# A change to a kernel

A Trainium2 kernel in raw Bass. Each change is traced through the code before it is run; then its result is given, and at the end why.

## The inputs

The reference program's inputs, by name, type and shape:

~~~text
x: float32 [4, 256, 128]
ctx_512: float32 [4, 256, 64]
L0_attn_in_w_cls: float32 [384, 128]
L0_attn_in_b_cls: float32 [384]
L0_attn_out_w_cls: float32 [128, 128]
L0_attn_out_b_cls: float32 [128]
L0_attn_in_w_loc: float32 [384, 128]
L0_attn_in_b_loc: float32 [384]
L0_attn_out_w_loc: float32 [128, 128]
L0_attn_out_b_loc: float32 [128]
L0_xattn_Wk: float32 [128, 128]
L0_xattn_bk: float32 [128]
L0_xattn_Wq: float32 [128, 128]
L0_xattn_bq: float32 [128]
L0_xattn_Wv: float32 [128, 128]
L0_xattn_bv: float32 [128]
L0_xattn_Wck: float32 [64, 128]
L0_xattn_bck: float32 [128]
L0_xattn_Wcq: float32 [128, 128]
L0_xattn_bcq: float32 [128]
L0_xattn_Wcv: float32 [64, 128]
L0_xattn_bcv: float32 [128]
L0_xattn_Wp: float32 [128, 128]
L0_xattn_bp: float32 [128]
L0_ffn_norm_weight: float32 [128]
L0_ffn_router_weight: float32 [16, 128]
L0_ffn_router_bias: float32 [16]
L0_ffn_fc1_weight: float32 [16, 512, 128]
L0_ffn_fc1_bias: float32 [16, 512]
L0_ffn_fc2_weight: float32 [16, 128, 512]
L0_ffn_fc2_bias: float32 [16, 128]
L1_attn_w_ln_z: float32 [128, 128]
L1_attn_b_ln_z: float32 [128]
L1_attn_w_dt: float32 [128, 128]
L1_attn_b_dt: float32 [128]
L1_attn_w_y: float32 [128, 128]
L1_attn_b_y: float32 [128]
L1_attn_w_yact: float32 [128, 128]
L1_attn_b_yact: float32 [128]
L1_attn_h0: float32 [128]
L1_attn_w_fc: float32 [512, 128]
L1_attn_b_fc: float32 [512]
L1_attn_w_fcact: float32 [512, 128]
L1_attn_b_fcact: float32 [512]
L1_attn_w_out: float32 [128, 512]
L1_attn_b_out: float32 [128]
L1_attn_g_sio: float32 [128]
L1_attn_g_ffn: float32 [128]
L1_xattn_Wq: float32 [128, 128]
L1_xattn_bq: float32 [128]
L1_xattn_Wk: float32 [64, 128]
L1_xattn_bk: float32 [128]
L1_xattn_Wv: float32 [64, 128]
L1_xattn_bv: float32 [128]
L1_xattn_Wo: float32 [128, 128]
L1_xattn_bo: float32 [128]
L1_ffn_Wr: float32 [128, 8]
L1_ffn_W1: float32 [8, 128, 192]
L1_ffn_W2: float32 [8, 192, 128]
L1_ffn_W3: float32 [8, 128, 192]
~~~

## The kernel

This version passes the check below. Parts that the changes do not touch are left out, as marked.

~~~python
import concourse.bass as bass
from concourse import mybir
from collections import namedtuple
from contextlib import ExitStack
F32 = mybir.dt.float32
BF16 = mybir.dt.bfloat16
U32 = mybir.dt.uint32
ALU = mybir.AluOpType
ACT = mybir.ActivationFunctionType
AX = mybir.AxisListType
BATCH, SEQ, D = 4, 256, 128
CTX_D = 64
HEADS, HD = 16, 8
WIN = 16
P = 128
TILES = BATCH * SEQ // P
TOK = BATCH * SEQ
QT = SEQ // P
E0, F0 = 16, 512
CAP = TOK // E0
PAIRS = E0 // 2
FT = F0 // P
# ... lines 23 to 27 left out
TAKEN = -3e38
# ... lines 29 to 42 left out
HALF = HEADS // 2
# ... lines 44 to 47 left out
LW = P + WIN
# ... lines 49 to 69 left out
def memory(nc, ctx):
# ... lines 71 to 76 left out
    m.dve_done, m.dve_count = ctx.enter_context(nc.semaphore("dve_done")), [0]
    def sb(name, shape, dt=F32):
        return ctx.enter_context(nc.sbuf_tensor(name, shape, dt))
    m.sb = sb
    m.bank = [ctx.enter_context(nc.psum_tensor(f"bank{i}", [P, 512], F32)) for i in range(8)]
# ... lines 82 to 89 left out
    m.xT = [sb(f"xT{i}", [P, TOK]) for i in range(2)]
    m.ctxT = sb("ctxT", [CTX_D, TOK])
    m.xres = sb("xres", [P, TILES, D])
# ... lines 93 to 104 left out
    m.ident = sb("ident", [P, P])
    m.identb = sb("identb", [P, P], BF16)
# ... lines 107 to 111 left out
    m.qk32 = [sb(f"qk32_{i}", [P, 2 * SEQ]) for i in range(2)]
# ... lines 113 to 119 left out
    m.hid = sb("hid", [P, 2, 512])
# ... lines 121 to 135 left out
def row(m, name):
    return m.rows[:, ROWS.index(name), :]
# ... lines 138 to 149 left out
def chain(engine, sem, count=None):
    count = [0] if count is None else count
    def link(ins):
        count[0] += 1
        ins.then_inc(sem, 1)
        engine.wait_ge(sem, count[0])
    return link
class ClassToken:
    def __init__(self, nc, m, dram, ctx):
        self.nc, self.m, self.dram = nc, m, dram
        def sem(n):
            m.stage_sems.append(nc.alloc_semaphore("pre_" + n))
            return m.stage_sems[-1]
        sb = lambda n, s, d=F32: ctx.enter_context(nc.sbuf_tensor("pre_" + n, s, d))
        self.in_w, self.in_x, self.in_c, self.in_rows, self.in_res = sem("in_w"), sem("in_x"), sem("in_c"), sem("in_rows"), sem("in_res")
        self.act_count = [0]
        self.const, self.achain, self.halves, self.rest = sem("const"), sem("achain"), sem("halves"), sem("rest")
# ... lines 167 to 169 left out
        self.uses = [(slot, "cls", i) for i, slot in enumerate(S_CLS[2:])]
# ... lines 171 to 182 left out
    def sync(self, sp, slot):
        m, dram = self.m, self.dram
# ... lines 185 to 197 left out
        if slot in S_LOADS:
# ... lines 199 to 210 left out
    def gpsimd(self, pool, slot):
# ... lines 212 to 223 left out
        def select(t, keep, fill, base, cm, pattern):
            step(g.affine_select(out=t, in_=t, compare_op=keep, fill=fill, base=base,
                                 pattern=pattern, channel_multiplier=cm))
# ... lines 227 to 259 left out
    def tensor(self, pe, slot):
        m, t, B = self.m, self.nc.tensor, self.m.bank
# ... lines 262 to 265 left out
        if slot == S_CLS[0]:
            t.matmul(B[3][:, 0:BATCH], w128(m, "cls_q"), m.xT[0][:, 0:TOK:SEQ], start=True, stop=True).then_inc(self.s_q, 1)
# ... lines 268 to 273 left out
        if slot == S_CLS[1]:
            pe.wait_ge(self.const, self.constants)
            pe.wait_ge(self.s_ke, 2)
            pe.wait_ge(self.s_qe, 1)
            for b in range(BATCH):
                t.matmul(B[3 + b // 2][0:HEADS, (b % 2) * SEQ:(b % 2 + 1) * SEQ], self.qblk[:, b, :],
                         self.kc[:, b * SEQ:(b + 1) * SEQ], start=True, stop=True).then_inc(self.s_sc, 1)
            pe.wait_ge(self.s_ve, 2)
        if slot == S_CLS[2]:
            pe.wait_ge(self.halves, len(H128) + len(H64))
            pe.wait_ge(self.m1_read, self.m1_no["cls", 0])
# ... lines 285 to 288 left out
            ins.then_inc(self.m1_full, 1)
        if slot == S_CLS[3]:
            pe.wait_ge(self.m1_read, self.m1_no["cls", 1])
# ... lines 292 to 295 left out
            ins.then_inc(self.m1_full, 1)
        if slot == S_CLS[4]:
            pe.wait_ge(self.m1_read, self.m1_no["cls", 2])
# ... lines 299 to 301 left out
            ins.then_inc(self.m1_full, 1)
    def scalar(self, act, slot):
        m, s, B = self.m, self.nc.scalar, self.m.bank
        link = chain(act, self.achain, self.act_count)
# ... lines 306 to 308 left out
        if slot == S_CLS[0] + 1:
            act.wait_ge(self.s_q, 1)
            link(s.activation(self.q4[:, :], B[3][:, 0:BATCH], ACT.Identity, bias=scol(m, "cls_q"), scale=SCALE))
            for c in range(2):
                act.wait_ge(self.s_k, c + 1)
                s.activation(self.kc[:, 512 * c:512 * c + 512], B[c][:, :], ACT.Identity,
                             bias=col(m, "cls_k")).then_inc(self.s_ke, 1)
        if slot == S_CLS[1] + 5:
            act.wait_ge(self.s_nm, 1)
            for b in range(BATCH):
                link(s.activation(self.pc[:, b, :], B[3 + b // 2][0:HEADS, (b % 2) * SEQ:(b % 2 + 1) * SEQ], ACT.Exp,
                                  bias=self.negm[:, b:b + 1], accum_out=self.den[:, b:b + 1]))
            s.copy(self.rd[:, :], self.den[:, :]).then_inc(self.s_ex, 1)
    def vector(self, dve, slot):
        m, v, B = self.m, self.nc.vector, self.m.bank
        link = chain(dve, m.dve_done, m.dve_count)
# ... lines 325 to 330 left out
        if slot == S_CLS[0] + 1:
            for name in H128[2:]:
                v.tensor_copy(half_dim_head(h128(m, name)), dim_half_head(w128(m, name))).then_inc(self.halves, 1)
            dve.wait_ge(self.const, 8)
            dve.wait_ge(self.achain, 2)
            v.tensor_tensor(self.qblk[:, :, :], self.hmask[:, :].unsqueeze(1).broadcast_to([P, BATCH, HEADS]),
                            self.q4[:, :].unsqueeze(2).broadcast_to([P, BATCH, HEADS]), ALU.mult).then_inc(self.s_qe, 1)
            dve.wait_ge(self.in_rows, 16)
            for c in range(2):
                dve.wait_ge(self.s_v, 4 * c + 4)
                v.tensor_tensor(self.vc[:, 4 * c:4 * c + 4, :], B[2 + 3 * c][:, :].rearrange("p (t e) -> p t e", e=D),
                                row(m, "cls_v").unsqueeze(1).broadcast_to([P, 4, D]), ALU.add).then_inc(self.s_ve, 1)
# ... lines 343 to 351 left out
        if slot == S_CLS[1] + 6:
            dve.wait_ge(self.s_ex, 1)
            link(v.reciprocal(self.negm[:, :], self.rd[:, :]))
            v.tensor_tensor(self.pc[:, :, :], self.pc[:, :, :], self.negm[:, :].unsqueeze(2).broadcast_to([HEADS, BATCH, SEQ]),
                            ALU.mult).then_inc(self.s_pn, 1)
        if slot == S_CLS[2] + 1:
            dve.wait_ge(self.m1_full, self.m1_no["cls", 0] + 1)
            v.tensor_copy(self.pcT[:, :, :], B[7][:, 0:TILES * HEADS].rearrange("p (t h) -> p t h", h=HEADS)).then_inc(self.m1_read, 1)
        if slot == S_CLS[3] + 1:
            dve.wait_ge(self.m1_full, self.m1_no["cls", 1] + 1)
            v.tensor_tensor(self.cx[:, :, :], B[7][:, 0:BATCH * HEADS].rearrange("p (b h) -> p b h", h=HEADS),
                            self.hmask[:, :].unsqueeze(1).broadcast_to([P, BATCH, HEADS]), ALU.mult).then_inc(self.m1_read, 1)
            dve.wait_ge(self.m1_read, self.m1_no["cls", 1] + 1)
            v.tensor_reduce(self.cc[:, :], self.cx[:, :, :], AX.X, ALU.add).then_inc(self.s_cxe, 1)
        if slot == S_CLS[4] + 1:
            dve.wait_ge(self.m1_full, self.m1_no["cls", 2] + 1)
            v.tensor_tensor(m.cls_z[:, :, :], B[7][0:1, :].rearrange("p (b d) -> p b d", d=D),
                            m.x[0][0:1, 0:TILES:QT, :], ALU.add).then_inc(self.m1_read, 1)
            dve.wait_ge(self.m1_read, self.m1_no["cls", 2] + 1)
            link(v.tensor_tensor(m.cls_z[:, :, :], m.cls_z[:, :, :],
                                 row(m, "cls_o")[0:1].unsqueeze(1).broadcast_to([1, BATCH, D]), ALU.add))
# ... lines 373 to 386 left out
S_PARTS = (3, 3, 4, 5, 6, 7)
F_FIRST = 12
S_CLS = (1, 5, 38, 42, 46)
FC_PARTS = 16
S_PICK = 50
S_LOGITS = tuple(16 * n + (FAR, LAST)[n == BATCH - 1].x1t + 2 for n in range(BATCH))
S_WEIGHTS = 16 + FAR.x1t + 5
S_COMB = 98
U_TURN = 10
S_UNITS = range(105, 122, 2)
# ... lines 397 to 404 stand in the diff
    view = parts[:, :, :, :]
    (row, _), (term, _), (half, _), _ = view.ap
    return bass.AP(view.tensor, view.offset + term * a, [[row, P], [term * (b - a) + half, 2], [1, SEQ]])
def stack_rows(m, n, h, side, rows):
    base = P // 2 * (h // HALF)
    return m.stack[n % 4][base:base + rows, h % HALF, side, :]
def keep_warm(nc, m, bank, times):
    for _ in range(times):
        nc.tensor.matmul(bank[:, :], m.identb[:, :], m.causal_qk[:, 0:4, :], start=True, stop=True)
# ... lines 414 to 417 left out
def scaled_variance(nc, out, var, eps):
    return nc.gpsimd.tensor_scalar(out, var, 1.0 + eps, LN_EPS * eps, ALU.mult, ALU.add)
# ... lines 420 to 427 left out
def attention_pipeline(nc, m, jobs, tag, max_banks, side=None, then=None, cleared=False, fill=16, dve_first=False, tight=False):
# ... lines 429 to 438 left out
    B = m.bank
    NMX, NST = max_banks, 5 - max_banks
    MX, ST, PV, M0, M1 = B[0:NMX], B[NMX:5], B[5:6], B[6], B[7]
# ... lines 442 to 456 left out
    for uses in (m0, m1):
        assert len({slot for slot, _, _ in uses}) == len(uses), "two uses of a shared bank in one slot"
    m0_no = {(s, n): i for i, (_, s, n) in enumerate(m0)}
    m1_no = {(s, n): i for i, (_, s, n) in enumerate(m1)}
    with ctx:
        def sem(n):
            m.stage_sems.append(nc.alloc_semaphore(tag + n))
            return m.stage_sems[-1]
        m0_full, m0_read, m1_full, m1_read = sem("m0_full"), sem("m0_read"), sem("m1_full"), sem("m1_read")
# ... lines 466 to 468 left out
        max_mm, max_read, scores, exps, pv_done = sem("max_mm"), sem("max_read"), sem("scores"), sem("exps"), sem("pv_done")
        nm_split, nm_rem, nmT_in = sem("nm_split"), sem("nm_rem"), sem("nmT_in")
        ot_in, y_ready, yT_in, x1_ready, x1T_in = sem("ot_in"), sem("y_ready"), sem("yT_in"), sem("x1_ready"), sem("x1T_in")
        res_ready, var_ready, rstd_ready, veps_ready = sem("res_ready"), sem("var_ready"), sem("rstd_ready"), sem("veps_ready")
        ones_in, kept, kept_dve = sem("ones_in"), sem("kept"), sem("kept_dve")
        window, xs_ready = sem("window"), sem("xs_ready")
        for part in sides:
# ... lines 476 to 491 left out
        def at(slot, offset):
            return start.index(slot - offset) if slot - offset in start else None
        def late(slot, step, more=0):
# ... lines 495 to 519 left out
        def _(sp):
# ... lines 521 to 535 left out
        def _(pool):
            g = nc.gpsimd
            two = [P, 2, SEQ]
            def splitting(n, step):
# ... lines 540 to 544 left out
                src, parts = m.qk32[n % 2][:, :].rearrange("p (c t) -> p c t", c=2), m.qkl[n % 2]
# ... lines 546 to 570 left out
            def keep_window(n, h):
                pool.wait_ge(exps, 16 * n + h + 1)
                part = m.prob[h % 8][:, 0:QT * LW].rearrange("p (k c) -> p k c", k=QT)
                first = part[:, 0, 0:WIN + 1]
                g.affine_select(out=first, in_=first, compare_op=ALU.is_ge, fill=0.0, base=-1,
                                pattern=[[0, WIN + 1]], channel_multiplier=1).then_inc(window, 1)
                pool.wait_ge(window, 2 * windows[0] + 1)
                g.affine_select(out=part, in_=part, compare_op=ALU.is_ge, fill=0.0, base=WIN,
                                pattern=[[-WIN, QT], [1, LW]], channel_multiplier=-1).then_inc(window, 1)
                pool.wait_ge(window, 2 * windows[0] + 2)
                g.affine_select(out=part, in_=part, compare_op=ALU.is_ge, fill=0.0, base=WIN,
                                pattern=[[WIN, QT], [-1, LW]], channel_multiplier=1).then_inc(kept, 1)
                windows[0] += 1
            def keep_past(n, h):
                pool.wait_ge(exps, 16 * n + h + 1)
                part = m.prob[h % 8].rearrange("p (k c) -> p k c", k=2)[:, :, 0:P]
                g.affine_select(out=part, in_=part, compare_op=ALU.is_ge, fill=0.0, base=0,
                                pattern=[[0, 2], [1, P]], channel_multiplier=-1).then_inc(kept, 1)
# ... lines 589 to 615 left out
        def _(pe):
            t = nc.tensor
            for slot in range(slots):
# ... lines 619 to 650 left out
                if n is not None:
# ... lines 652 to 655 left out
                    for k in range(QT):
                        lo = j.b * SEQ + k * P
# ... lines 658 to 737 left out
                for k in range(QT):
                    n, r = inside(slot, S_PV + k)
                    if n is not None and r % 4 == 0:
# ... lines 741 to 757 left out
                        for a, b in zip(cuts, cuts[1:]):
                            for i in range(4):
                                h = 4 * g + i
                                lo = (g // 2) * SEQ
                                ins = t.matmul(PV[n % len(PV)][32 * i:32 * i + 32, lo + a:lo + b],
                                               m.vaug[n % 4][:, k, h, :], m.prob[h % 8][:, o0 + a - q0:o0 + b - q0],
                                               start=(k == 0 and g % 2 == 0), stop=(k == 1 and g % 2 == 1),
                                               skip_group_check=True)
# ... lines 766 to 770 left out
        def _(act):
            s = nc.scalar
            for slot in range(slots):
# ... lines 774 to 776 left out
                if n is not None:
# ... lines 778 to 782 left out
                    s.activation(m.qk32[n % 2][:, SEQ:2 * SEQ], M0[:, SEQ:2 * SEQ], ACT.Identity,
                                 bias=j.cols[1]).then_inc(m0_read, 1)
# ... lines 785 to 831 left out
        def _(dve):
            v = nc.vector
            link = chain(dve, m.dve_done, m.dve_count)
            def split_first():
                src, parts = m.qk32[0][:, :].rearrange("p (c t) -> p c t", c=2), m.qkl[0]
# ... lines 837 to 851 left out
            for slot in range(slots):
# ... lines 853 to 857 left out
                if n is not None:
                    j = jobs[n]
                    dve.wait_ge(m1_full, m1_no["v", n] + 1)
                    if n >= 4:
                        dve.wait_ge(pv_done, 4 * (n - 3))
# ... lines 863 to 868 left out
                    ins.then_inc(m1_read, 1)
                    dve.wait_ge(m1_read, m1_no["v", n] + 1)
                    v.sem_inc(v_in, 1)
# ... lines 872 to 877 left out
                if n is not None:
# ... lines 879 to 893 left out
                    v.sem_inc(y_ready, 1)
                n = late(slot, OUT, 1)
                if n is not None and jobs[n].out:
                    j = jobs[n]
                    o, i = j.out, out_no[n]
                    dve.wait_ge(m1_full, m1_no["a_out", n] + 1)
                    dve.wait_ge(res_ready, i + 1)
                    ts = slice(QT * j.b, QT * j.b + QT)
                    v.tensor_tensor(m.z[:, :, :], M1[:, 0:SEQ].rearrange("p (q d) -> p q d", q=QT),
                                    m.xres[:, ts, :], ALU.add).then_inc(m1_read, 1)
                    dve.wait_ge(m1_read, m1_no["a_out", n] + 1)
# ... lines 905 to 912 left out
                if n is not None and jobs[n].out:
# ... lines 914 to 916 left out
                    if n in scaled:
# ... lines 918 to 920 left out
                        ins.then_inc(xs_ready, 1)
# ... lines 922 to 924 left out
                    ins.then_inc(x1_ready, 1)
                n = at(slot, S_SHIFT - 2)
                if n is not None:
# ... lines 928 to 933 left out
                    v.tensor_tensor(parts[:, :, HEADS:2 * HEADS], x[:, :, :], parts[:, :, 0:HEADS],
                                    ALU.subtract).then_inc(nm_split, 1)
                n, r = inside(slot, S_MAX)
                if n is not None and r < len(jobs[n].units):
# ... lines 938 to 942 left out
                    v.tensor_reduce(m.nmax[n % 2][:, qt, h0:h0 + nh],
                                    MX[c % NMX][:, 0:nh * (k1 - k0)].rearrange("p (h k) -> p h k", h=nh),
                                    AX.X, ALU.max, negate=True).then_inc(max_read, 1)
            if then:
                then.vector_on(dve)
def layer0_attention(nc, m, dram):
    with ExitStack() as ctx:
# ... lines 950 to 952 left out
        for b in range(BATCH):
            j = Job(LOCAL, b, "local", m.xT[0], m.xT[0], P, (h128(m, "loc_q"), h128(m, "loc_k"), w128(m, "loc_v")),
                    (scol(m, "loc_q"), col(m, "loc_k")), row(m, "loc_v"),
                    out=dict(w=w128(m, "loc_o"), bias="loc_o", x=m.x[0], y=m.x[1], xT=m.xT[1], cls=True, wait=None))
            j.out_of = None
            jobs.append(j)
        for b in range(BATCH):
# ... lines 960 to 963 left out
            j = Job(FULL, b, "cross", m.xT[1], m.ctxT, CTX_D, (h128(m, "cross_q"), h64(m, "cross_k"), w64(m, "cross_v")),
                    (scol(m, "cross_q"), col(m, "cross_k")), row(m, "cross_v"), first=True,
                    out=dict(w=w128(m, "self_o"), bias="self_o", x=m.x[1], y=m.x[2], xT=None, cls=False, wait=b + 1))
            j.out_of = b + 1
            jobs.append(j)
        attention_pipeline(nc, m, jobs, "l0_", max_banks=3, side=lambda c: [ClassToken(nc, m, dram, c), choice], then=choice,
                           fill=F_FIRST, tight=True)
def layer1_cross(nc, m, router, last_norm, top2):
    jobs = []
    for b in range(BATCH):
        j = Job(FULL, b, "enc", m.xT[1], m.ctxT, CTX_D, (h128(m, "enc_q"), h64(m, "enc_k"), w64(m, "enc_v")),
                (scol(m, "enc_q"), col(m, "enc_k")), row(m, "enc_v"),
                out=dict(w=w128(m, "enc_o"), bias="enc_o", x=m.x[1], y=m.x[2], xT=m.xT[0], cls=False, wait=None))
# ... lines 977 to 979 left out
def expert_choice(nc, m, dram, ctx, rec):
    part = Core()
    sem = lambda n: m.ctx.enter_context(nc.semaphore("moe_" + n))
    sb = lambda n, s, d=F32: ctx.enter_context(nc.sbuf_tensor("moe_" + n, s, d))
    B = m.bank
    a = m.arena
    bf = lambda lo, n: a[:, lo:lo + n].bitcast(BF16)
    onehot = bf(0, 4096).rearrange("p (t s) -> p t s", t=TILES)
    onehotT = bf(4096, 4096).rearrange("p (r t) -> p r t", r=PAIRS)
    fc2 = a[:, 8192:16384].rearrange("p (e f d) -> p e f d", e=E0, f=FT)
    xn = a[:, 16384:17408].rearrange("p (t d) -> p t d", t=TILES)
# ... lines 991 to 1003 stand in the diff
    inv = sb("inv", [P, TILES])
    gate = sb("gate", [P, TILES, E0])
    pick = sb("pick", [P, TILES, E0])
    grem = sb("grem", [P, TILES, E0])
    gl = sb("gl", [P, TILES, 3, E0], BF16)
    gslot = sb("gslot", [P, PAIRS])
    iota_s = sb("iota_s", [P, CAP], BF16)
    iota_i = sb("iota_i", [P, CAP], mybir.dt.int32)
# ... lines 1012 to 1019 stand in the diff
    hid = [m.hid[:, i, :].rearrange("p (a b c) -> p a b c", a=2, c=CAP) for i in range(2)]
    hact = [m.qk32[i][:, :].rearrange("p (a b c) -> p a b c", a=2, c=CAP) for i in range(2)]
    yg = m.xT[1][:, :].rearrange("p (r d) -> p r d", d=D)
    ygl = bf(17408, 1536).rearrange("p (l r d) -> p l r d", l=3, r=PAIRS)
    r_in, w_in, fc2_in, const, pchain = sem("r_in"), sem("w_in"), sem("fc2_in"), sem("const"), sem("pchain")
    xn_ready, xnT_mm, xnT_in, lg_mm, lg_in = [sem(n) for n in ("xn_ready", "xnT_mm", "xnT_in", "lg_mm", "lg_in")]
    lgT_mm, lgT_in, pos_ready, posT_mm, posT_in, pos_out, slotted = [sem(n) for n in (
        "lgT_mm", "lgT_in", "pos_ready", "posT_mm", "posT_in", "pos_out", "slotted")]
    spread = [sem(f"spread{k}") for k in range(PAIRS // 2)]
    pos_rows = nc.dram_tensor("pos_rows", (E0, TOK), BF16).ap()
    xnl_ready, oh_ready, xe_mm, xe_in, gl_ready, gs_mm, gs_in = [sem(n) for n in (
# ... lines 1031 to 1044 stand in the diff
                sp.dma_start(b2[64 * half:64 * half + 64, :, :], src.to_broadcast([64, PAIRS, D])).then_inc(w_in, 16)
# ... lines 1046 to 1057 stand in the diff
        for k in range(PAIRS // 2):
            sp.wait_ge(spread[k], 64)
        sp.wait_ge(h_mm, PAIRS)
# ... lines 1061 to 1070 stand in the diff
        pool.wait_ge(const, 1)
        link(g.tensor_copy(pmod[:, :], pmod_i[:, :]))
        link(g.tensor_scalar(pm64[:, :], pmod[:, :], float(CAP + 1), -float(CAP), ALU.is_ge, ALU.mult))
# ... lines 1074 to 1091 stand in the diff
        for k in range(4):
            ts = slice(2 * k, 2 * k + 2)
            pool.wait_ge(var_ready, k + 1)
            link(scaled_variance(nc, m.veps[:, ts], m.mv[:, ts, 1], RMS_EPS))
# ... lines 1096 to 1140 stand in the diff
            for c in range(2):
                for l in range(3):
                    ins = t.matmul(B[c][:, :], xnl[:, l, i, :], onehot[:, i, 512 * c:512 * c + 512],
                                   start=(i == 0 and l == 0), stop=(i == TILES - 1 and l == 2))
                if i == TILES - 1:
                    ins.then_inc(xe_mm, 1)
        keep_warm(nc, m, B[7], F_EXPERT)
        pe.wait_ge(xe_in, 2)
        pe.wait_ge(m.fc_loaded, 16 * FC_PARTS)
        pe.wait_ge(fc2_in, 16)
        def second(r):
            pe.wait_ge(h_act, r + 1)
            for f in range(FT):
                for half in range(2):
                    ins = t.matmul(B[4 + r // 4][64 * half:64 * half + 64, (r % 4) * D:(r % 4 + 1) * D],
                                   hact[r % 2][:, half, f, :], fc2[:, 2 * r + half, f, :],
                                   start=(f == 0), stop=(f == FT - 1), skip_group_check=True)
# ... lines 1158 to 1165 left out
        def scatter(c):
            pe.wait_ge(ygl_ready, c + 1)
            for i in range(TILES):
                for r in range(4 * c, 4 * c + 4):
                    for l in range(3):
                        ins = t.matmul(out_rows(i), onehotT[:, r, i * P:(i + 1) * P],
                                       ygl[:, l, r, :], start=False, stop=(r == PAIRS - 1 and l == 2), skip_group_check=True)
                if c == 1:
                    ins.then_inc(out_mm, 1)
        for r in range(PAIRS):
            if r >= 2:
                pe.wait_ge(h_in, r - 1)
            for half in range(2):
                keep_warm(nc, m, B[7], F_EXPERT)
                e = 2 * r + half
                for f in range(FT):
                    o = (half * FT + f) * CAP
                    ins = t.matmul(B[r % 2][:, o:o + CAP], m.fcw[:, e * F0 + f * P:e * F0 + (f + 1) * P],
                                   xeT[:, e * CAP:(e + 1) * CAP], start=True, stop=True)
            ins.then_inc(h_mm, 1)
            if r >= 1:
                second(r - 1)
            if r == 3:
                slot_gates()
        second(PAIRS - 1)
        pe.wait_ge(gs_in, PAIRS)
        pe.wait_ge(slotted, PAIRS)
        for i in range(TILES):
            t.matmul(out_rows(i), m.ident[:, :], x2[:, i, :], start=(i % 2 == 0), stop=False, skip_group_check=True)
# ... lines 1195 to 1231 stand in the diff
            act.wait_ge(xe_mm, c + 1)
            s.copy(xeT[:, 512 * c:512 * c + 512], B[c][:, :]).then_inc(xe_in, 1)
        for r in range(PAIRS):
            act.wait_ge(h_in, r + 1)
            if r >= 2:
# ... lines 1237 to 1270 stand in the diff
                            iota_s[:, :].unsqueeze(1).broadcast_to([P, E0, CAP]),
                            posT[:, i, :].unsqueeze(2).broadcast_to([P, E0, CAP]), ALU.is_equal).then_inc(oh_ready, 1)
        def slots_of(r):
            if r % 2 == 0:
                dve.wait_ge(spread[r // 2], 64)
            v.tensor_scalar(onehotT[:, r, :], onehotT[:, r, :], pmod[:, :], None, ALU.is_equal).then_inc(slotted, 1)
        def bias_in(r):
            dve.wait_ge(h_mm, r + 1)
            if r >= 2:
                dve.wait_ge(h_act, r - 1)
            v.tensor_tensor(hid[r % 2][:, :, :, :].rearrange("p o f c -> p (o f) c"),
                            B[r % 2][:, :].rearrange("p (g c) -> p g c", c=CAP),
                            b1[:, 2 * r:2 * r + 2, :].rearrange("p o f -> p (o f)").unsqueeze(2).broadcast_to([P, 2 * FT, CAP]),
                            ALU.add).then_inc(h_in, 1)
        def softmax():
            dve.wait_ge(ex_in, 1)
            link(v.tensor_reduce(red[:, :], gate[:, :, :], AX.X, ALU.add))
            link(v.reciprocal(inv[:, :], red[:, :]))
            link(v.tensor_tensor(gate[:, :, :], gate[:, :, :], inv[:, :].unsqueeze(2).broadcast_to([P, TILES, E0]), ALU.mult))
            link(v.tensor_scalar(pick[:, :, :], posT[:, :, :], 1.0, None, ALU.is_ge))
            link(v.tensor_tensor(gate[:, :, :], gate[:, :, :], pick[:, :, :], ALU.mult))
        def assigned():
            link(v.tensor_reduce(red[:, :], gate[:, :, :], AX.X, ALU.add))
            link(v.tensor_scalar(inv[:, :], red[:, :], 0.0, None, ALU.is_equal))
# ... lines 1295 to 1297 left out
        def gate_terms():
# ... lines 1299 to 1301 left out
            v.tensor_tensor(gl[:, :, 2, :], grem[:, :, :], gl[:, :, 1, :], ALU.subtract).then_inc(gl_ready, 1)
# ... lines 1303 to 1315 left out
        def y_terms(c):
# ... lines 1317 to 1321 left out
            v.tensor_tensor(ygl[:, 2, rs], rem, ygl[:, 1, rs], ALU.subtract).then_inc(ygl_ready, 1)
# ... lines 1323 to 1351 left out
        def norm_out(k):
# ... lines 1353 to 1356 left out
            if k % 2:
                ins.then_inc(rec.xn_ready, 1)
# ... lines 1359 to 1367 left out
    part.sync, part.gpsimd, part.tensor, part.scalar, part.vector = sync, gpsimd, tensor, scalar, vector
    part.sync_on, part.gpsimd_on, part.tensor_on, part.scalar_on, part.vector_on = sync_on, gpsimd_on, tensor_on, scalar_on, vector_on
    return part
def recurrence(nc, m, dram, ctx):
    part = Core()
    sem = lambda n: m.ctx.enter_context(nc.semaphore("rec_" + n))
    sb = lambda n, s, d=F32: ctx.enter_context(nc.sbuf_tensor("rec_" + n, s, d))
    B = m.bank
    a = m.arena
    x3, xr = m.x[0], m.x[2]
    xnT, xn = m.xT[0], m.x[1]
    zg, fg, og, sg, h, yT = [a[:, 8192 + 1024 * i:9216 + 1024 * i] for i in range(6)]
    hid = [a[:, 14336:16384].rearrange("p (f t) -> p f t", f=FT), a[:, 8192:10240].rearrange("p (f t) -> p f t", f=FT)]
# ... lines 1381 to 1384 left out
    ms_ready, rs_ready, xn_ready, tr_mm, tr_in = [sem(n) for n in ("ms_ready", "rs_ready", "xn_ready", "tr_mm", "tr_in")]
# ... lines 1386 to 1391 left out
    part.xn_ready = xn_ready
    def tiles(c):
# ... lines 1394 to 1396 left out
    def sync_on(sp):
        sp.dma_start(m.fcw[:, 0:4608], dram["last"]).then_inc(m.last_loaded, 16)
    def gpsimd_on(pool):
        g = nc.gpsimd
        def power(c, done, count):
            g.tensor_tensor(m.rstd[:, tiles(c)], m.veps[:, tiles(c)], m.eps[:, 0:1].broadcast_to([P, 4]), ALU.pow).then_inc(done, 1)
            pool.wait_ge(done, count)
        def rows_back():
# ... lines 1405 to 1409 left out
            for c in range(2):
                pool.wait_ge(xn_ready, c + 1)
                g.tensor_tensor(x3[:, tiles(c), :], xn[:, tiles(c), :], m.rstd[:, tiles(c)].unsqueeze(2).broadcast_to([P, 4, D]),
                                ALU.mult).then_inc(scaled_in, 1)
# ... lines 1414 to 1486 left out
    def scalar_on(act):
        s = nc.scalar
        def turned(c, g, count):
            act.wait_ge(tr_mm, count)
            s.activation(xnT[:, cols(c)], B[c][:, :], ACT.Copy, scale=col(m, g)).then_inc(tr_in, 1)
# ... lines 1492 to 1521 left out
    def vector_on(dve):
        v = nc.vector
        link = chain(dve, m.dve_done, m.dve_count)
        def by_tile(t):
            return t.rearrange("p (t d) -> p t d", d=D)
# ... lines 1527 to 1592 left out
    part.sync_on, part.gpsimd_on, part.tensor_on, part.scalar_on, part.vector_on = sync_on, gpsimd_on, tensor_on, scalar_on, vector_on
    return part
class LastNorm:
    def __init__(self, nc, m):
        self.nc, self.m = nc, m
        sem = lambda n: m.ctx.enter_context(nc.semaphore("late_" + n))
        self.uses = [(S_NORMED, "normed", 0)]
# ... lines 1600 to 1628 left out
        link = chain(dve, m.dve_done, m.dve_count)
# ... lines 1630 to 1643 left out
class Router:
    def __init__(self, nc, m, out, ctx):
        self.nc, self.m, self.out = nc, m, out
        sem = lambda n: m.ctx.enter_context(nc.semaphore("top_" + n))
        sb = lambda n, s, d=F32: ctx.enter_context(nc.sbuf_tensor("top_" + n, s, d))
        self.uses = [(slot, "lg", n) for n, slot in enumerate(S_LOGITS)] + [(S_COMB, "comb", 0)]
# ... lines 1650 to 1652 left out
        self.wr = sb("wr", [P, E1])
        self.lg = sb("lg", [P, TILES, E1])
        self.top = sb("top", [P, TILES, 8])
# ... lines 1656 to 1666 left out
    def logits(self, bank, n):
# ... lines 1668 to 1705 left out
    def turned(self, bank, c):
        return self.nc.scalar.copy(self.combT[:, 512 * c:512 * c + 512], bank[0:E1, :])
# ... lines 1708 to 1730 left out
    def tensor(self, pe, slot):
        M1 = self.m.bank[7]
        if slot in S_LOGITS:
# ... lines 1734 to 1751 left out
        link = chain(dve, m.dve_done, m.dve_count)
        for n, first in enumerate(S_LOGITS):
# ... lines 1754 to 1768 left out
class Top2:
    def __init__(self, nc, m, out, router):
        self.nc, self.m, self.out, self.router = nc, m, out, router
        sem = lambda n: m.ctx.enter_context(nc.semaphore("top_" + n))
        B, a = m.bank, m.arena
        self.uses = []
        self.w1, self.w3 = m.fcw[:, 0:HT * P], m.fcw[:, HT * P:2 * HT * P]
        self.w2 = m.fcw[:, 2 * HT * P:3 * HT * P].rearrange("p (f d) -> p f d", d=D)
        self.hid = [a[:, 16384 + 512 * i:16896 + 512 * i] for i in range(2)]
# ... lines 1778 to 1782 left out
        self.var_ready, self.rstd_ready, self.stored, self.done = sem("var_ready"), sem("rstd_ready"), sem("stored"), sem("done")
    def hidden(self, pe, u):
        m, t, B = self.m, self.nc.tensor, self.m.bank
# ... lines 1786 to 1794 left out
        xT = m.xT[0][:, 512 * c:512 * c + 512]
# ... lines 1796 to 1831 left out
        if slot in S_UNITS:
# ... lines 1833 to 1880 left out
        link = chain(dve, m.dve_done, m.dve_count)
# ... lines 1882 to 1908 left out
def build(nc, dram, out):
    with ExitStack() as ctx:
        m = memory(nc, ctx)
        layer0_attention(nc, m, dram)
        last = {"wr": dram["last_r"], "y": out}
        router = Router(nc, m, last, ctx)
        layer1_cross(nc, m, router, LastNorm(nc, m), Top2(nc, m, last, router))
def kernel(**inputs):
# ... lines 1917 to 1970 left out
    dram = {k: nc.dram_tensor("in_" + k, v.shape, mybir.dt.from_np(v.dtype), kind="ExternalInput").ap() for k, v in arrays.items()}
# ... lines 1972 to 1975 left out
~~~

## The check

Each version is built for the chip and then run in the instruction-level simulator with its race detector on. The run must end, and the outputs must be finite and agree with the reference within bounds. A version can fail by a data race, a semaphore race, a deadlock, NaN or inf, wrong values, a read of memory that it has not written, or a refusal by the build. The simulator fills memory that was never written with NaN and refuses most reads of bytes that still belong to an earlier tile.

## Change 1, to the kernel above

~~~diff
--- before.py
+++ after.py
@@ -397,8 +397,11 @@
 S_NORMED, S_NEEDED = 10, 32 - PRE
 S_LOADS = list(range(96, 96 + 2 * (FC_PARTS + 3), 2))
 F_ROUTE = 18
-GROUPS = ((0, 512), (512, 768), (768, 1024))
-S_ROUTER, S_NORM_COL, S_OPEN = 140, 226, 230
+QUARTER = P // BATCH
+EARLY = QUARTER * (BATCH - 1)
+S_ROUTER, S_NORM_COL, S_OPEN = 140, 186, 226
+S_TURN, S_ROUTED = ((196, 0, 4), (216, 4, 6)), ((199, (0, 1)), (219, (2,)))
+S_DRAW, S_GATHER, S_MERGE = 222, 230, (238, 238, 239, 242, 242)
 def stack_rest(nc, m, sem, side):
     nc.gpsimd.memset(m.stack_sides[:, :, side, :], (0.0, BF16_ONES)[side]).then_inc(sem, 1)
 def q_then_k(parts, a, b):
@@ -991,13 +994,22 @@
     xnl = bf(17408, 1536).rearrange("p (l t d) -> p l t d", l=3, t=TILES)
     xeT = a[:, 18944:19968]
     xnT = m.xT[0]
-    logits = m.xres[0:E0, :, :].rearrange("p t d -> p (t d)")
-    work = m.x[0][0:E0, :, :].rearrange("p t d -> p (t d)")
-    top8 = sb("top8", [E0, 8])
-    ones = sb("ones", [E0, TOK], BF16)
-    posb = sb("posb", [E0, TOK], BF16)
-    taken = m.xT[0][0:E0, 0:TOK // 2].bitcast(BF16)
-    count = m.xT[0][0:E0, TOK // 2:TOK].bitcast(BF16)
+    flat = m.hid[:, :, :].rearrange("p a c -> p (a c)")
+    logits = flat[:, 0:SEQ]
+    pooled = flat[0:E0, SEQ:2 * SEQ + CAP]
+    three = flat[0:E0, 2 * SEQ + CAP:3 * SEQ]
+    lists = flat[0:EARLY, 3 * SEQ + CAP:3 * SEQ + 2 * CAP]
+    highest = flat[0:E0, 3 * SEQ + 2 * CAP:3 * SEQ + 3 * CAP]
+    work = m.qk32[0][0:EARLY, 0:SEQ]
+    ones = sb("ones", [P, SEQ], BF16)
+    posb = sb("posb", [P, SEQ], BF16)
+    compared = m.xT[0][:, 0:SEQ].bitcast(BF16).rearrange("p (k t) -> p k t", k=2)
+    ranks = m.xT[0][:, SEQ:2 * SEQ].bitcast(BF16).rearrange("p (k t) -> p k t", k=2)
+    placed = m.xT[0][:, 2 * SEQ:3 * SEQ].bitcast(BF16).rearrange("p (k t) -> p k t", k=2)
+    kept = m.xT[0][:, 3 * SEQ:3 * SEQ + SEQ // 2].bitcast(BF16)
+    fact = sb("fact", [P, 3])
+    before_it = sb("before_it", [P, P], BF16)
+    of_expert = sb("of_expert", [P, P], BF16)
     posT = sb("posT", [P, TILES, E0], BF16)
     lgT = sb("lgT", [P, TILES, E0])
     red = sb("red", [P, TILES])
@@ -1012,8 +1024,8 @@
     pmod_i = sb("pmod_i", [P, 1], mybir.dt.int32)
     pmod = sb("pmod", [P, 1])
     pm64 = sb("pm64", [P, 1])
-    wr = sb("wr", [P, E0])
-    rb = sb("rb", [E0, 1])
+    wr = sb("wr", [P, QUARTER])
+    rb = sb("rb", [P, 1])
     norm_col = sb("norm_col", [P, 1])
     b1 = sb("b1", [P, E0, FT])
     b2 = sb("b2", [P, PAIRS, D])
@@ -1031,14 +1043,18 @@
         "xnl_ready", "oh_ready", "xe_mm", "xe_in", "gl_ready", "gs_mm", "gs_in")]
     h_mm, h_in, h_act, y_mm, ygl_ready, out_mm = [sem(n) for n in (
         "h_mm", "h_in", "h_act", "y_mm", "ygl_ready", "out_mm")]
+    padded, counted, count_mm, drawn = sem("padded"), sem("counted"), sem("count_mm"), sem("drawn")
     var_ready, rms_ready, ex_in, rounds, turning = sem("var_ready"), sem("rms_ready"), sem("ex_in"), sem("rounds"), sem("turning")
     x2, x3 = m.x[2], m.x[0]
     out_rows = lambda i: (B[2], B[3], B[6], B[7])[i // 2][:, (i % 2) * D:(i % 2 + 1) * D]
-    part.uses = [(S_NORM_COL, "norm_col", 0), (S_OPEN, "xs", 0)]
+    part.uses = ([(S_NORM_COL, "norm_col", 0)] + [(slot, "xs", k) for k, (slot, _, _) in enumerate(S_TURN)]
+                 + [(slot, "routed", k) for k, (slot, _) in enumerate(S_ROUTED)])
     def sync(sp, slot):
         if slot == S_ROUTER:
-            sp.dma_start(wr[:, :], dram["routerT"]).then_inc(r_in, 16)
-            sp.dma_start(rb[:, :], dram["router_b"]).then_inc(r_in, 16)
+            sp.wait_ge(padded, 2)
+            sp.dma_start(wr[:, 0:E0], dram["routerT"]).then_inc(r_in, 16)
+            for b in range(BATCH):
+                sp.dma_start(rb[QUARTER * b:QUARTER * b + E0, :], dram["router_b"]).then_inc(r_in, 16)
             sp.dma_start(b1[:, :, :], dram["fc1b"]).then_inc(w_in, 16)
             for half in range(2):
                 src = dram["fc2b"].rearrange("(r o) d -> o r d", o=2)[half:half + 1, :, :]
@@ -1046,12 +1062,13 @@
     def sync_on(sp):
         sp.wait_ge(part.pv_done, 12 * BATCH)
         sp.dma_start(fc2, dram["fc2T"]).then_inc(fc2_in, 16)
-        sp.wait_ge(r_in, 32)
+        sp.wait_ge(r_in, 16 + 16 * BATCH)
         sp.wait_ge(w_in, 48)
         sp.wait_ge(fc2_in, 16)
         sp.wait_ge(pos_ready, 1)
-        sp.dma_start(pos_rows, posb[:, :]).then_inc(pos_out, 16)
-        sp.wait_ge(pos_out, 16)
+        for b in range(BATCH):
+            sp.dma_start(pos_rows[:, b * SEQ:(b + 1) * SEQ], posb[QUARTER * b:QUARTER * b + E0, :]).then_inc(pos_out, 16)
+        sp.wait_ge(pos_out, 16 * BATCH)
         for e in range(E0):
             sp.dma_start(onehotT[CAP * (e % 2):CAP * (e % 2 + 1), e // 2, :],
                          pos_rows[e:e + 1, :].to_broadcast([CAP, TOK])).then_inc(spread[e // 4], 16)
@@ -1061,10 +1078,13 @@
         rec.sync_on(sp)
     pool_count = [0]
     def gpsimd(pool, slot):
+        g = nc.gpsimd
+        link = chain(pool, pchain, pool_count)
+        if slot == S_ROUTER - 2:
+            g.memset(wr[:, :], 0.0).then_inc(padded, 1)
+            g.memset(rb[:, :], 0.0).then_inc(padded, 1)
         if slot != S_OPEN:
             return
-        g = nc.gpsimd
-        link = chain(pool, pchain, pool_count)
         link(g.iota(iota_i[:, :], pattern=[[1, CAP]], base=1, channel_multiplier=0))
         link(g.iota(pmod_i[:, :], pattern=[[0, 1]], base=1, channel_multiplier=1))
         g.tensor_copy(iota_s[:, :], iota_i[:, :]).then_inc(const, 1)
@@ -1074,18 +1094,27 @@
         g.tensor_tensor(pmod[:, :], pmod[:, :], pm64[:, :], ALU.add).then_inc(const, 1)
         pool.wait_ge(const, 2)
         g.memset(ones[:, :], 1.0).then_inc(const, 1)
-        pool.wait_ge(const, 3)
+        g.memset(fact[:, :], 0.0).then_inc(const, 1)
+        for matrix, quarters in ((before_it, range(1, BATCH)), (of_expert, range(1 - BATCH, BATCH))):
+            link(g.memset(matrix[:, :], 0.0))
+            for q in quarters:
+                link(g.affine_select(out=matrix[:, :], in_=matrix[:, :], compare_op=ALU.not_equal, fill=1.0,
+                                     base=QUARTER * q, pattern=[[-1, P]], channel_multiplier=1))
+        g.sem_inc(const, 1)
+        pool.wait_ge(const, 5)
     def gpsimd_on(pool):
         g = nc.gpsimd
         link = chain(pool, pchain, pool_count)
-        pool.wait_ge(xnT_mm, 2)
-        pool.wait_ge(xn_ready, 2)
+        pool.wait_ge(part.xs_ready, BATCH)
+        pool.wait_ge(part.pv_done, 9 * BATCH)
+        link(g.tensor_tensor(xn, m.x[1][:, :, :], row(m, "moe_norm").unsqueeze(1).broadcast_to([P, TILES, D]), ALU.mult))
+        pool.wait_ge(xnT_mm, 1)
         link(g.tensor_copy(xnl[:, 0], xn))
         link(g.tensor_tensor(m.x[1][:, :, :], xn, xnl[:, 0], ALU.subtract))
         link(g.tensor_copy(xnl[:, 1], m.x[1][:, :, :]))
         g.tensor_tensor(xnl[:, 2], m.x[1][:, :, :], xnl[:, 1], ALU.subtract).then_inc(xnl_ready, 1)
         pool.wait_ge(xnl_ready, 1)
-        pool.wait_ge(lg_in, 3)
+        pool.wait_ge(lg_in, 1)
         pool.wait_ge(fc2_in, 16)
         nc.clear_and_free_semaphores(m.stage_sems)
         m.stage_sems = []
@@ -1096,45 +1125,48 @@
             g.tensor_tensor(m.rms[:, ts], m.veps[:, ts], m.eps[:, 0:1].broadcast_to([P, 2]), ALU.pow).then_inc(rms_ready, 1)
             pool.wait_ge(rms_ready, k + 1)
         rec.gpsimd_on(pool)
-    def turned(pe, bank, first, tiles, done):
-        for i in tiles:
+    def turned(bank, first, last, done):
+        for i in range(first, last):
             ins = nc.tensor.transpose(bank[:, (i - first) * P:(i - first + 1) * P], m.x[1][:, i, :], m.ident[:, :])
         ins.then_inc(done, 1)
-    def routed(pe, bank, k):
-        pe.wait_ge(xnT_in, k + 1)
-        lo, hi = GROUPS[k]
-        nc.tensor.matmul(bank[0:E0, 0:hi - lo], wr[:, :], xnT[:, lo:hi], start=True, stop=True).then_inc(lg_mm, 1)
+    def routed(bank, sequences, done):
+        for b in sequences:
+            ins = nc.tensor.matmul(bank[QUARTER * b:QUARTER * (b + 1), 0:SEQ], wr[:, :], xnT[:, b * SEQ:(b + 1) * SEQ], start=True, stop=True)
+        ins.then_inc(done, 1)
     def tensor(pe, slot):
         t, M1 = nc.tensor, B[7]
         if slot == S_NORM_COL:
             pe.wait_ge(part.m1_read, part.m1_no["norm_col", 0])
             t.transpose(M1[:, 0:P], row(m, "moe_norm"), m.ident[:, :]).then_inc(part.m1_full, 1)
-        if slot == S_OPEN:
-            pe.wait_ge(part.m1_read, part.m1_no["xs", 0])
-            pe.wait_ge(part.xs_ready, 2)
-            turned(pe, M1, 0, range(0, 4), part.m1_full)
-        if slot == S_OPEN + 4:
-            pe.wait_ge(part.xs_ready, 3)
-            turned(pe, B[1], 4, range(4, 6), xnT_mm)
-        if slot == S_OPEN + 7:
-            pe.wait_ge(r_in, 32)
-            routed(pe, B[0], 0)
-        if slot == S_OPEN + 9:
-            routed(pe, B[2], 1)
+        for k, (at, lo, hi) in enumerate(S_TURN):
+            if slot == at:
+                pe.wait_ge(part.m1_read, part.m1_no["xs", k])
+                pe.wait_ge(part.xs_ready, hi // QT)
+                turned(M1, lo, hi, part.m1_full)
+        for k, (at, sequences) in enumerate(S_ROUTED):
+            if slot == at:
+                pe.wait_ge(r_in, 16 + 16 * BATCH)
+                pe.wait_ge(part.m1_read, part.m1_no["routed", k])
+                routed(M1, sequences, part.m1_full)
     def tensor_on(pe):
         t = nc.tensor
-        pe.wait_ge(part.xs_ready, 4)
-        turned(pe, B[3], 6, range(6, 8), xnT_mm)
-        routed(pe, B[1], 2)
-        pe.wait_ge(lg_in, 3)
-        for i in range(TILES):
-            t.transpose(B[4][:, i * E0:(i + 1) * E0], logits[:, i * P:(i + 1) * P], m.ident[0:E0, 0:E0]).then_inc(lgT_mm, 1)
-        pe.wait_ge(rounds, CAP // 8 - 1)
+        pe.wait_ge(part.xs_ready, BATCH)
+        turned(B[3], TILES - QT, TILES, xnT_mm)
+        pe.wait_ge(xnT_in, 1)
+        routed(B[1], (BATCH - 1,), lg_mm)
+        pe.wait_ge(lg_in, 1)
+        for q in range(QT):
+            t.transpose(B[4][:, q * P:(q + 1) * P], logits[:, q * P:(q + 1) * P], m.ident[:, :]).then_inc(lgT_mm, 1)
+        pe.wait_ge(drawn, 1)
         keep_warm(nc, m, B[7], F_ROUTE)
+        pe.wait_ge(counted, 1)
+        pe.wait_ge(const, 5)
+        t.matmul(B[2][:, 0:2], before_it[:, :], ranks[:, :, SEQ - 1], start=True, stop=False, skip_group_check=True)
+        t.matmul(B[2][:, 1:2], of_expert[:, :], ranks[:, 0, SEQ - 1:SEQ], start=False, stop=True, skip_group_check=True).then_inc(count_mm, 1)
         pe.wait_ge(pos_ready, 1)
-        for i in range(TILES):
-            t.transpose(B[5][:, i * E0 // 2:(i + 1) * E0 // 2].bitcast(BF16), posb[:, i * P:(i + 1) * P],
-                        m.identb[0:E0, 0:E0]).then_inc(posT_mm, 1)
+        for q in range(QT):
+            t.transpose(B[5][:, q * P // 2:(q + 1) * P // 2].bitcast(BF16), posb[:, q * P:(q + 1) * P],
+                        m.identb[:, :]).then_inc(posT_mm, 1)
         pe.wait_ge(xnl_ready, 1)
         for i in range(TILES):
             pe.wait_ge(oh_ready, i + 1)
@@ -1195,37 +1227,32 @@
         scatter(0)
         scatter(1)
         rec.tensor_on(pe)
-    def weighed_by_norm(act, bank, k):
-        lo, hi = GROUPS[k]
-        return nc.scalar.activation(xnT[:, lo:hi], bank[:, 0:hi - lo], ACT.Copy, scale=norm_col[:, :])
-    def with_bias(act, bank, k):
-        act.wait_ge(lg_mm, k + 1)
-        lo, hi = GROUPS[k]
-        nc.scalar.activation(logits[:, lo:hi], bank[0:E0, 0:hi - lo], ACT.Identity, bias=rb[:, :]).then_inc(lg_in, 1)
+    def weighed_by_norm(bank, lo, hi):
+        return nc.scalar.activation(xnT[:, lo * P:hi * P], bank[:, 0:(hi - lo) * P], ACT.Copy, scale=norm_col[:, :])
+    def with_bias(bank, sequences):
+        lanes = slice(QUARTER * sequences[0], QUARTER * (sequences[-1] + 1))
+        return nc.scalar.activation(logits[lanes, :], bank[lanes, 0:SEQ], ACT.Identity, bias=rb[lanes, :])
     def scalar(act, slot):
         s, M1 = nc.scalar, B[7]
         if slot == S_NORM_COL + 1:
             act.wait_ge(part.m1_full, part.m1_no["norm_col", 0] + 1)
             s.copy(norm_col[:, :], M1[:, 0:1]).then_inc(part.m1_read, 1)
             act.wait_ge(part.m1_read, part.m1_no["norm_col", 0] + 1)
-        if slot == S_OPEN + 1:
-            act.wait_ge(part.m1_full, part.m1_no["xs", 0] + 1)
-            weighed_by_norm(act, M1, 0).then_inc(part.m1_read, 1)
-            act.wait_ge(part.m1_read, part.m1_no["xs", 0] + 1)
-            s.sem_inc(xnT_in, 1)
-        if slot == S_OPEN + 5:
-            act.wait_ge(xnT_mm, 1)
-            weighed_by_norm(act, B[1], 1).then_inc(xnT_in, 1)
-        if slot == S_OPEN + 8:
-            act.wait_ge(r_in, 32)
-            with_bias(act, B[0], 0)
-        if slot == S_OPEN + 11:
-            with_bias(act, B[2], 1)
+        for k, (at, lo, hi) in enumerate(S_TURN):
+            if slot == at + 1:
+                act.wait_ge(part.m1_full, part.m1_no["xs", k] + 1)
+                weighed_by_norm(M1, lo, hi).then_inc(part.m1_read, 1)
+        for k, (at, sequences) in enumerate(S_ROUTED):
+            if slot == at + 1:
+                act.wait_ge(r_in, 16 + 16 * BATCH)
+                act.wait_ge(part.m1_full, part.m1_no["routed", k] + 1)
+                with_bias(M1, sequences).then_inc(part.m1_read, 1)
     def scalar_on(act):
         s = nc.scalar
-        act.wait_ge(xnT_mm, 2)
-        weighed_by_norm(act, B[3], 2).then_inc(xnT_in, 1)
-        with_bias(act, B[1], 2)
+        act.wait_ge(xnT_mm, 1)
+        weighed_by_norm(B[3], TILES - QT, TILES).then_inc(xnT_in, 1)
+        act.wait_ge(lg_mm, 1)
+        with_bias(B[1], (BATCH - 1,)).then_inc(lg_in, 1)
         act.wait_ge(lgT_in, 1)
         s.activation(gate[:, :, :], lgT[:, :, :], ACT.Exp).then_inc(ex_in, 1)
         for c in range(2):
@@ -1237,34 +1264,61 @@
                 act.wait_ge(y_mm, r - 1)
             s.activation(hact[r % 2][:, :, :, :], hid[r % 2][:, :, :, :], ACT.Gelu).then_inc(h_act, 1)
         rec.scalar_on(act)
-    def weighed_rows(lo, hi):
-        return nc.vector.tensor_tensor(xn[:, lo:hi], m.x[1][:, lo:hi, :], row(m, "moe_norm").unsqueeze(1).broadcast_to([P, hi - lo, D]), ALU.mult)
+    def draw(link, source, out, spent, i):
+        v = nc.vector
+        eight = out[:, 8 * i:8 * i + 8]
+        link(v.max(eight, spent if i else source))
+        if i < CAP // 8 - 1:
+            link(v.match_replace(out=spent, in_to_replace=eight, in_values=spent if i else source, imm_value=TAKEN))
     def vector(dve, slot):
-        if slot == S_OPEN + 2:
-            dve.wait_ge(part.xs_ready, 3)
-            dve.wait_ge(part.pv_done, 9 * BATCH)
-            weighed_rows(0, 6).then_inc(xn_ready, 1)
+        v = nc.vector
+        link = chain(dve, m.dve_done, m.dve_count)
+        if slot == S_DRAW:
+            dve.wait_ge(part.m1_read, part.m1_no["routed", 1] + 1)
+        if S_DRAW <= slot < S_DRAW + CAP // 8:
+            draw(link, logits[0:EARLY, :], lists, work, slot - S_DRAW)
+        if slot == S_GATHER:
+            for b in range(BATCH - 1):
+                link(v.tensor_copy(three[:, CAP * b:CAP * (b + 1)], lists[QUARTER * b:QUARTER * b + E0, :]))
+        for i, at in enumerate(S_MERGE):
+            if slot == at:
+                draw(link, three, pooled[:, 0:CAP], three, i)
     def vector_on(dve):
         v = nc.vector
         link = chain(dve, m.dve_done, m.dve_count)
-        dve.wait_ge(part.xs_ready, 4)
-        weighed_rows(6, 8).then_inc(xn_ready, 1)
-        dve.wait_ge(lg_in, 3)
+        for i in range(len(S_MERGE), CAP // 8):
+            draw(link, three, pooled[:, 0:CAP], three, i)
+        dve.wait_ge(lg_in, 1)
+        link(v.tensor_copy(pooled[:, CAP:CAP + SEQ], logits[EARLY:EARLY + E0, :]))
         for i in range(CAP // 8):
-            src = logits if i == 0 else work
-            v.max(top8[:, :], src[:, :]).then_inc(rounds, 1)
-            dve.wait_ge(rounds, i + 1)
-            link(v.match_replace(out=work[:, :], in_to_replace=top8[:, :], in_values=src[:, :], imm_value=TAKEN))
-        dve.wait_ge(const, 3)
-        link(v.tensor_scalar(taken, work[:, :], TAKEN, None, ALU.is_equal))
-        link(v.tensor_tensor_scan(count, ones[:, :], taken, 0.0, ALU.mult, ALU.add))
-        v.tensor_tensor(posb[:, :], count, taken, ALU.mult).then_inc(pos_ready, 1)
-        dve.wait_ge(lgT_mm, 8)
-        lt = B[4][:, 0:TILES * E0].rearrange("p (t e) -> p t e", e=E0)
-        link(v.tensor_reduce(red[:, :], lt, AX.X, ALU.max))
-        v.tensor_tensor(lgT[:, :, :], lt, red[:, :].unsqueeze(2).broadcast_to([P, TILES, E0]), ALU.subtract).then_inc(lgT_in, 1)
-        dve.wait_ge(posT_mm, 8)
-        v.tensor_copy(posT[:, :, :], B[5][:, 0:TILES * E0 // 2].bitcast(BF16).rearrange("p (t e) -> p t e", e=E0)).then_inc(posT_in, 1)
+            draw(link, pooled, highest, pooled, i)
+            if i == CAP // 16 - 1:
+                v.sem_inc(drawn, 1)
+        dve.wait_ge(const, 5)
+        for b in range(BATCH):
+            link(v.tensor_copy(fact[QUARTER * b:QUARTER * b + E0, 0:1], highest[:, CAP - 1:CAP]))
+        for k, op in enumerate((ALU.is_gt, ALU.is_equal)):
+            link(v.tensor_scalar(compared[:, k, :], logits, fact[:, 0:1], None, op))
+        for k in range(2):
+            link(v.tensor_tensor_scan(ranks[:, k, :], ones[:, :], compared[:, k, :], 0.0, ALU.mult, ALU.add))
+        v.sem_inc(counted, 1)
+        dve.wait_ge(count_mm, 1)
+        link(v.tensor_copy(fact[:, 1:3], B[2][:, 0:2]))
+        for k in range(2):
+            link(v.scalar_tensor_tensor(out=placed[:, k, :], in0=ranks[:, k, :], scalar=fact[:, 1 + k:2 + k], in1=compared[:, k, :],
+                                        op0=ALU.add, op1=ALU.mult))
+        link(v.tensor_scalar(kept, placed[:, 1, :], float(CAP), None, ALU.is_le))
+        link(v.tensor_tensor(kept, kept, placed[:, 1, :], ALU.mult))
+        v.tensor_tensor(posb[:, :], placed[:, 0, :], kept, ALU.add).then_inc(pos_ready, 1)
+        dve.wait_ge(lgT_mm, QT)
+        by_seq = lambda x: x.rearrange("p (q b e) -> p b q e", q=QT, b=BATCH)[:, :, :, 0:E0]
+        by_tile = lambda x: x.rearrange("p (b q) e -> p b q e", b=BATCH)
+        lt = by_seq(B[4][:, 0:QT * P])
+        top = red[:, :].rearrange("p (b q) -> p b q", b=BATCH)
+        link(v.tensor_reduce(top, lt, AX.X, ALU.max))
+        v.tensor_tensor(by_tile(lgT[:, :, :]), lt, top.unsqueeze(3).broadcast_to([P, BATCH, QT, E0]), ALU.subtract).then_inc(lgT_in, 1)
+        dve.wait_ge(posT_mm, QT)
+        v.tensor_copy(by_tile(posT[:, :, :]), by_seq(B[5][:, 0:QT * P // 2].bitcast(BF16))).then_inc(posT_in, 1)
         dve.wait_ge(posT_in, 1)
         for i in range(TILES):
             v.tensor_tensor(onehot[:, i, :].rearrange("p (e s) -> p e s", e=E0),
~~~

### Trace

1. Hunks in order.
 - Constants: `QUARTER`=32, `EARLY`=96, `S_NORM_COL` 186, `S_OPEN` 226, `S_TURN`, `S_ROUTED`, `S_DRAW` 222, `S_GATHER` 230, `S_MERGE`.
 - Buffers: `logits`, `pooled`, `three`, `lists`, `highest` in `m.hid`; `work` in `m.qk32[0]`; `compared`, `ranks`, `placed`, `kept` in `m.xT[0]`; new `fact`, `before_it`, `of_expert`; wider `wr`, `rb`.
 - Semaphores `padded`, `counted`, `count_mm`, `drawn`; more M1 uses.
 - sync: five router DMAs, four position DMAs.
 - gpsimd: padding memsets, two 0/1 matrices, `xn` moved here, changed waits before `clear_and_free_semaphores`.
 - tensor: transposes and router matmuls on B[7], B[3], B[1], then B[4], B[2], B[5].
 - scalar: weighting and bias per quarter.
 - vector: draws in slots, merge, threshold, scans, positions.

2. Sub-ranges of `flat` [128,1024]: `logits` 0:256, `pooled` 256:576, `three` 576:768, `lists` 832:896, `highest` 896:960. These are disjoint. `pooled` is 320 wide, which is 64 + 256. `kept` is 128 fp32 columns, so 256 bf16. All shapes fit. `ones` and `posb` shrink from 2048 to 512 bytes a partition, so space is not in question.

3. Padding. `g.memset(wr...)` and `g.memset(rb...)` run at slot 138 and give `padded`=2. SP waits for 2 at slot 140 and then loads. `r_in` reaches 16 + 64 = 80, and both PE and ACT wait for 80. Lanes 16 to 31 of each quarter get logits 0, which is finite.

4. Router on M1. Slot 196 transposes tiles 0..3 into 512 columns. ACT at 197 writes `xnT` 0:512 with `m1_read`. PE at 199 waits `m1_no["routed", 0]`, which counts that read, so the removed `xnT_in` wait is covered. Outputs sit on partitions 0:32 and 32:64. The second round is 216/217/219/220, output on 64:96. The last sequence uses B[3], `xnT_in`=1, B[1][96:128], `lg_mm`=1, `lg_in`=1. Each start partition is a multiple of 32 and matches its column tile.

5. Can slot 216 block on `xs_ready` 3? Nothing printed gives the exact producing slot. Job starts appear to be 16 apart, and job 9 would start near 144. A guess, without a printed line behind it, is that production would be before about 208. No cycle is visible. Whether two M1 uses share a slot depends on the left-out list.

6. B[1], B[3] and B[2] reuse. PE waits `xs_ready` 4 before B[3] and B[1]. DVE gave that after its maxima of the last job, and the job's output needed its exponentials. B[2] follows `counted`. No bank conflict shows.

7. Draws. DVE at 222 waits `m1_no["routed", 1] + 1`, so lanes 0:96 are written. Slots 222..229 give i=0..7; i=0 reads `logits` and writes `work`, the middle i=4 reads and replaces in `work`, and i=7 has no replace. Slot 230 copies quarters 0, 1, 2 into `three`. Merge i=0..4 is in slots up to 242, and i=5..7 in `vector_on`. The number of slots is left out. Every step uses `link`, so same-engine reads are ordered.

8. Threshold. `pooled` 0:64 holds the best 64 of three sequences and 64:320 the fourth. The eighth draw makes `highest[:, 63]` the 64th value. Each quarter of `fact` receives it bit for bit. `fact` was cleared earlier by Pool, and `const` counts 1, 2, 3, 4, 5 with DVE and PE waiting 5.

9. Matrices. The select fills where 32q + k - m = 0. For `before_it` that is k = m-32, m-64, m-96, the earlier sequences; `of_expert` covers all seven offsets. As lhsT, column 0 gets the greater-than count before it. Column 1 gets the equal count before it plus, by the second `start=False` matmul, the total greater-than. The Trainium skill's PSUM page says a matmul without `first_mm` adds where the bit is set, and the first matmul set column 1. Correct.

10. Values. Greater tokens take 1..T, equal tokens T+1.., cut at 64. Slots are a permutation of the former ones. A padding lane counts at most 256 in `ranks`, exact in bf16, and larger padding values are never sliced out. Real experts stay small.

11. Transposes. Column q*128 + 32b + e is viewed as b, q, e and stored in tile 2b+q, which is tokens b*256 + q*128. `posT` and `lgT` are right. The patterns have three free dimensions, which fits the element pairs of the layout. The DMAs raise `pos_out` to 64, and 64 is awaited.

12. `xn` on Pool waits `xs_ready` 4 and `pv_done` 36, the same conditions DVE used. Overwriting `m.x[1]` waits for `xnT_mm` 1, given by the last transposes on PE, whose matmuls complete in program order. `xT[0]` is overwritten by DVE only after `lg_in`, hence after the last router matmul.

13. The clear. Pool formerly waited `xn_ready` 2, whose second increment came from DVE in `vector_on`, after the whole slot loop. Now it waits `xs_ready` 4, `pv_done` 36, `xnT_mm` 1, its own `xnl_ready`, `lg_in` 1 and `fc2_in`. Which of these says where DVE is? PE and ACT are covered by `lg_in`, and SP by `fc2_in`. For DVE, `lg_in` goes back through `lg_mm`, `xnT_in`, `xnT_mm` to `xs_ready` 4 only.

14. Does DVE touch a stage semaphore after the fourth `xs_ready`? In the pipeline body `ins.then_inc(xs_ready, 1)` stands inside `if n in scaled`, and afterwards, at the outer level, `ins.then_inc(x1_ready, 1)` runs for every job with an output. So the last job raises `x1_ready` after `xs_ready` 4. `x1_ready` comes from `sem(...)`, which appends to `m.stage_sems`, and Pool clears that list.

15. Could another path order it? The last cross job has `xT=None` and `cls=False`, so its output has no visible transposition that would wait `x1_ready`. The next DVE signals are `drawn`, `counted`, `pos_ready`, and Pool waits for none before the clear. Lines 922 to 924 and Pool's lines 589 to 615 are left out and could hold a wait. On the printed lines the last increment and the clear are unordered. In time the increment normally comes long before, since Pool first does several full-tile operations, so values would be unaffected; only a race detector would see it.

16. Weighing. The selection arithmetic, aliases and counts close. The riskiest data access, `work` over `m.qk32[0]`, follows maxima that needed the split of job 10. The open fault is the dropped `xn_ready` wait, which was the only one placing DVE past the pipeline before the stage semaphores are cleared. The forecast is a semaphore race there, with a pass possible if a left-out wait orders it.

Verdict before the run: it fails with a semaphore race (chance of passing: 45 in 100).

### Result

The version failed with a semaphore race.

~~~text
SemaphoreRace: Pool (I-832) clears semaphore 220:l0_x1_ready from 8 to 0 but is not ordered after these increments of it, which may then land after it:
  DVE (I-5657) (incremented it to 8)
~~~

## Trying a fix

Steps 13 to 15 found this. DVE (I-5657) is the `x1_ready` increment to 8, after the fourth `xs_ready`; Pool (I-832) is the clear from 8 to 0. Pool can wait for a signal from `vector_on`; `drawn` is the earliest, lies outside `m.stage_sems`, and follows a chained DVE completion.

~~~diff
--- before.py
+++ after.py
@@ -1116,4 +1116,5 @@
         pool.wait_ge(xnl_ready, 1)
         pool.wait_ge(lg_in, 1)
+        pool.wait_ge(drawn, 1)
         pool.wait_ge(fc2_in, 16)
         nc.clear_and_free_semaphores(m.stage_sems)
~~~

`drawn` is raised after DVE has left the slot loop and waited for later draws, so every stage increment of DVE precedes the clear. Its path needs `lg_in` and nothing that Pool does after the clear, so no cycle appears. No buffer or count changes. What remains is a second fault hidden by this one, in the reused buffers or the left-out slot lists, which the printed lines do not show. Chance of passing: 84 in 100.

The patched version passed the check.

The run confirms that `pool.wait_ge(drawn, 1)` orders the clear and that no second fault follows in the simulator; the patched version was not run on a chip. It cures the fault and keeps the whole change. It gives up the overlap of the clear with the draws before `drawn`. Pool's next work waits for `var_ready`, and no printed line raises that before `drawn`. "`drawn` is the earliest" is false: each `link` of those draws raises `dve_done` sooner.

## Why change 1 failed

The rule, that a clear must be ordered after the increments of what it clears, comes from the message. Before the change, Pool's wait for `xn_ready` 2 kept it: DVE gave the second increment in `vector_on`, behind its whole slot loop.

On a chip a late increment would leave a freed semaphore nonzero. Pool does several full-tile operations first, so it is unlikely to be that late; not run, and no skill page is cited for it.

The trace in hindsight. Steps 13 and 14 decided it, and they hold: the lost `xn_ready` wait, then the increment behind `xs_ready` 4. Recounted and holding: `r_in` 16 + 64 = 80, `const` 5, `pos_out` 64, `pooled` 64 + 256 = 320. Step 5's "before about 208" and step 16's "needed the split of job 10" rested on left-out lines or a guess. Step 15's "values would be unaffected" is an estimate of time, and no run tests it on a chip. The result settles the doubt of step 15: the left-out lines hold no ordering wait. The patched version passes, so the space, arithmetic and alias doubts close for the simulator only.

To carry over. When a change removes a semaphore wait that stands before a semaphore clear, for example because work moved to another engine, check whether that wait also ordered an engine's last increments before the clear, following that engine's program order beyond the signal still awaited.
